# A change to a kernel

A Trainium2 kernel in raw Bass. Each change is traced through the code before it is run; then its result is given, and at the end why.

## The inputs

The reference program's inputs, by name, type and shape:

~~~text
x: float32 [2, 256, 128]
ctx_768: float32 [2, 512, 96]
L0_xattn_Wq: float32 [128, 1024]
L0_xattn_Wk: float32 [96, 1024]
L0_xattn_Wv: float32 [96, 1024]
L0_xattn_Wout: float32 [1024, 128]
L0_xattn_bout: float32 [128]
L0_ffn_Wg: float32 [128, 8]
L0_ffn_bg: float32 [8]
L0_ffn_We: float32 [8, 128, 128]
L0_ffn_be: float32 [8, 128]
L1_xattn_Wq: float32 [128, 128]
L1_xattn_bq: float32 [128]
L1_xattn_Wk: float32 [96, 128]
L1_xattn_bk: float32 [128]
L1_xattn_Wv: float32 [96, 128]
L1_xattn_bv: float32 [128]
L1_ffn_Wg: float32 [8, 128]
L1_ffn_W1: float32 [8, 512, 128]
L1_ffn_b1: float32 [8, 512]
L1_ffn_Wo: float32 [128, 256]
L1_ffn_bo: float32 [128]
L2_xattn_W_d2v: float32 [128, 96]
L2_xattn_b_d2v: float32 [128]
L2_xattn_W_img: float32 [128, 128]
L2_xattn_b_img: float32 [128]
L2_xattn_W_txt: float32 [128, 128]
L2_xattn_b_txt: float32 [128]
L2_xattn_W_att0: float32 [64, 128]
L2_xattn_b_att0: float32 [64]
L2_xattn_W_att1: float32 [64, 128]
L2_xattn_b_att1: float32 [64]
L2_xattn_W_f1: float32 [512, 256]
L2_xattn_b_f1: float32 [512]
L2_xattn_W_f2: float32 [128, 512]
L2_xattn_b_f2: float32 [128]
L2_ffn_sim_matrix: float32 [128, 16]
L2_ffn_gates: float32 [16]
L2_ffn_q_proj: float32 [16, 128, 128]
L2_ffn_k_proj: float32 [16, 128, 128]
L2_ffn_v_proj: float32 [16, 128, 128]
L2_ffn_o_proj: float32 [16, 128, 128]
L3_xattn_Wq: float32 [128, 128]
L3_xattn_bq: float32 [128]
L3_xattn_Wkv: float32 [256, 96]
L3_xattn_bkv: float32 [256]
L3_xattn_Wo: float32 [128, 128]
L3_xattn_bo: float32 [128]
L3_ffn_Wr: float32 [128, 8]
L3_ffn_W1: float32 [8, 128, 512]
L3_ffn_W3: float32 [8, 128, 512]
L3_ffn_W2: float32 [8, 512, 128]
~~~

## The kernel

This version passes the check below. Parts that the changes do not touch are left out, as marked.

~~~python
from contextlib import ExitStack
import concourse.bass as bass
from concourse import mybir
F32 = mybir.dt.float32
BF16 = mybir.dt.bfloat16
ALU = mybir.AluOpType
ACT = mybir.ActivationFunctionType
X = mybir.AxisListType.X
RMAX = bass.bass_isa.ReduceOp.max
P = 128
B = 2
D = 128
# ... lines 13 to 22 left out
        self.engine, self.semaphore = engine, semaphore
        self.base, self.step, self.turn, self.per = 0, 0, None, 0
# ... lines 25 to 33 left out
        self.base, self.step, self.turn, self.per = self.base + self.step, 0, turn, per
# ... lines 35 to 37 left out
def wide(ap, n):
    return ap.unsqueeze(2).broadcast_to([ap.shape[0], ap.shape[1], n])
def build(nc, i, out):
    with ExitStack() as ctx:
        def sb(name, shape, dt=F32):
            return ctx.enter_context(nc.sbuf_tensor(name, shape, dt))
        def sem(name):
            return ctx.enter_context(nc.semaphore(name))
        PS = ctx.enter_context(nc.psum_tensor("PS", [P, 8, 512], F32))
        def bank(b):
            return PS[:, b, :]
# ... lines 49 to 54 left out
        identb = sb("identb", [P, P], BF16)
# ... lines 56 to 61 left out
        room = sb("room", [P, 12288])
# ... lines 63 to 89 left out
        def const_pool(pool):
# ... lines 91 to 96 left out
            nc.gpsimd.tensor_copy(identb[:], ident[:]).then_inc(ident_done, 1)
# ... lines 98 to 102 left out
        def ln_stats_dve(dve, link, n, piece=0):
# ... lines 104 to 125 left out
        def ln_pool(pool, link, n, pieces=(0, 1)):
# ... lines 127 to 133 left out
        def warm_pe(b, count):
            for _ in range(count):
                nc.tensor.matmul(bank(b), identb[:], pick5[:, 0:4, :], start=True, stop=True)
        def ln_pe(pe, n, spare=None, piece=0):
# ... lines 138 to 140 left out
            for t in tiles:
# ... lines 142 to 145 left out
                if spare is not None:
                    warm_pe(spare, 1 if t < tiles[-1] else 3)
# ... lines 148 to 156 left out
        wqT = place(6144, [P, H0, D])
        wkT = place(7168, [P, H0, C])
        wvT = place(7936, [P, H0, C])
        A_all = place_weights(4096, [P, H0, C])
        M_all = place_weights(4864, [C, H0, D])
        A_head = sb("A_head", [P, C])
        T_head = place(8704, [C, N])
        probs = place(0, [P, 2, M])
        probsT = place(2048, [P, MT, N])
        mixT = place(9216, [C, N])
        neg_max = sb("neg_max", [P, T])
        row_sum = sb("row_sum", [P, T])
        row_inv = sb("row_inv", [P, T])
        bout = sb("bout", [P, D])
        l0_first_loaded = sem("l0_first_loaded")
        l0_qk_loaded = sem("l0_qk_loaded")
        l0_loaded = sem("l0_loaded")
        fold_turned = sem("fold_turned")
        fold_dve = sem("fold_dve")
        fold_act = sem("fold_act")
        l0_A = sem("l0_A")
        l0_query = sem("l0_query")
        l0_T = sem("l0_T")
        l0_first_query = sem("l0_first_query")
        l0_first_T = sem("l0_first_T")
        l0_scores = sem("l0_scores")
        l0_negmax = sem("l0_negmax")
        l0_probs = sem("l0_probs")
# ... lines 185 to 203 stand in the diff
                ins = nc.tensor.matmul(bank(4 + half)[:, q * P:q * P + C], wqT[:, h, :], wkT[:, h, :],
                                       start=True, stop=True)
            ins.then_inc(fold_turned, 1)
        def fold_M_pe(pe, half):
            for q in range(4):
                h = 4 * half + q
                ins = nc.tensor.matmul(bank(6 + half)[0:C, q * P:(q + 1) * P], wvT[:, h, :], wout[:, h, :],
                                       start=True, stop=True)
            ins.then_inc(fold_turned, 1)
        def fold_first_act(act):
            act.wait_ge(fold_turned, 1)
            act_copy(A_head[:], bank(3)[:, 0:C]).then_inc(l0_A, 1)
        def fold_A_copy(eng, copy, half, done):
            heads = slice(FOLD_HEADS[half][0], FOLD_HEADS[half][-1] + 1)
            eng.wait_ge(fold_turned, 2 + half)
            copy(A_all[:, heads, :], quarters(4 + half)[:, FOLD_HEADS[half][0] % 4:4, 0:C]).then_inc(done, 1)
        def fold_M_copy(eng, copy, half, done):
            eng.wait_ge(fold_turned, 4 + half)
            copy(M_all[:, 4 * half:4 * half + 4, :], quarters(6 + half)[0:C]).then_inc(done, 1)
        def at(g):
            return slice(g, g + 1) if isinstance(g, int) else bass.ds(g, 1)
        def act_copy(dst, src):
            return nc.scalar.activation(dst, src, ACT.Copy)
        def l0_scores_pe(pe, t):
            for half in range(2):
                ins = nc.tensor.matmul(bank(2 * (t % 2) + half), T_head[:, t * P:(t + 1) * P],
                                       ctxT[:, half * 512:(half + 1) * 512], start=True, stop=True)
            ins.then_inc(l0_scores, 1)
# ... lines 232 to 253 left out
        def l0_head_pe(pe, h, last):
# ... lines 255 to 264 left out
            if first:
                pe.wait_ge(fold_dve, 2)
                pe.wait_ge(fold_act, 2)
            if not last:
                l4_early_pe(pe, h, 2)
                l0_query_pe(pe, h + 1)
            l0_turn_pe(pe, h, 2)
            l0_mixed_pe(pe, h, 0)
            l0_turn_pe(pe, h, 3)
            if last:
                whole_max_turn_pe(pe, 2)
                l0_out_pe(pe, h, 0)
                l0_mixed_pe(pe, h, 1)
                whole_max_spread_pe(pe, 2)
                pe.wait_ge(l3_ones, 1)
                pe.wait_ge(l4_feat, 4)
                ln_pe(pe, 1, None, 0)
                l0_out_pe(pe, h, 1)
                return
            pe.wait_ge(l0_T, h + 2)
            l0_scores_pe(pe, 0)
            l0_mixed_pe(pe, h, 1)
            l0_scores_pe(pe, 1)
            pe.wait_ge(l0_mixT, h + 1)
            for t in range(T):
                ins = nc.tensor.matmul(bank(6)[:, t * P:(t + 1) * P], mixT[:, t * P:(t + 1) * P],
                                       M_all[:, at(h), :], start=True, stop=True)
            ins.then_inc(l0_headout, 1)
        def l0_out_pe(pe, h, half):
            pe.wait_ge(l0_mixT, h + half + 1)
            for t in (2 * half, 2 * half + 1):
                ins = nc.tensor.matmul(bank(half)[:, t * P:(t + 1) * P], mixT[:, t * P:(t + 1) * P], M_all[:, at(h), :],
# ... lines 297 to 317 stand in the diff
            for h in range(L0_LOOP, H0):
                l0_head_pe(pe, h, h == H0 - 1)
        def l0_max_dve(dve, link, h, t):
            dve.wait_ge(l0_scores, T * h + (t + 1))
            nc.vector.tensor_reduce(neg_max[:, t:t + 1], PS[:, 2 * (t % 2):2 * (t % 2) + 2, :],
                                    mybir.AxisListType.XY, ALU.max, negate=True).then_inc(l0_negmax, 1)
        def l0_turned_dve(dve, h, t):
            dve.wait_ge(l0_turned, 2 * T * h + (2 * t + 1))
            nc.vector.tensor_copy(probsT[:, 0:4, t * P:(t + 1) * P], quarters(4)).then_inc(l0_free_a, 1)
        def l0_head_dve(dve, link, h, last):
            for t in range(T):
                if t == T - 1:
                    l4_early_dve(dve, link, h, 1)
                l0_turned_dve(dve, h, t)
                if t == 0:
                    l4_early_dve(dve, link, h, 0)
                if t < T - 2:
                    l0_max_dve(dve, link, h, t + 2)
                if t == 0 and isinstance(h, int) and h == 0:
                    fold_M_copy(dve, nc.vector.tensor_copy, 0, fold_dve)
                    dve.wait_ge(l0_loaded, 16 * 4)
                    dve.wait_ge(ln_rows, T)
                    nc.vector.tensor_tensor(x[:], x[:], bout[:].unsqueeze(1).broadcast_to([P, T, D]), ALU.add).then_inc(l0_added, 1)
            dve.wait_ge(l0_probs, T * h + T)
            link(nc.vector.reciprocal(row_inv[:], row_sum[:]))
            if last:
                l0_add_dve(dve, h, 0)
                ln_stats_dve(dve, link, 1, 0)
                whole_max_dve(dve, 2)
                ln_rows_dve(dve, 1, 0)
                l4_early_dve(dve, link, h, 2)
                l0_add_dve(dve, h, 1)
                return
            l0_max_dve(dve, link, h + 1, 0)
            l4_early_dve(dve, link, h, 2)
            l0_max_dve(dve, link, h + 1, 1)
            dve.wait_ge(l0_headout, h + 1)
            dve.wait_ge(l0_added, h + 1)
            for t in range(T):
                ins = nc.vector.scalar_tensor_tensor(out=x[:, t, :], in0=quarters(6)[:, t, :], scalar=row_inv[:, t:t + 1],
                                                     in1=x[:, t, :], op0=ALU.mult, op1=ALU.add)
            ins.then_inc(l0_added, 1)
        def l0_add_dve(dve, h, half):
            dve.wait_ge(l0_headout, h + half + 1)
            dve.wait_ge(l0_added, h + 1)
            for t in (2 * half, 2 * half + 1):
                nc.vector.scalar_tensor_tensor(out=x[:, t, :], in0=quarters(half)[:, t, :], scalar=row_inv[:, t:t + 1],
# ... lines 365 to 373 stand in the diff
                link.enter(h - 1, 1)
                l0_head_dve(dve, link, h, False)
            link.leave(L0_LOOP - 1)
            for h in range(L0_LOOP, H0):
                l0_head_dve(dve, link, h, h == H0 - 1)
        def l0_exp_act(act, h, t):
            act.wait_ge(l0_negmax, T * h + (t + 1))
            nc.scalar.activation(probs[:, t % 2, :].rearrange("p (b k) -> p b k", b=2), PS[:, 2 * (t % 2):2 * (t % 2) + 2, :],
                                 ACT.Exp, bias=neg_max[:, t:t + 1],
                                 accum_out=row_sum[:, t:t + 1]).then_inc(l0_probs, 1)
        def l0_head_act(act, h, last):
            for t in range(T):
                act.wait_ge(l0_turned, 2 * T * h + (2 * t + 2))
                act_copy(probsT[:, 4:8, t * P:(t + 1) * P], quarters(5)).then_inc(l0_free_b, 1)
                if t == 0:
                    l4_early_act(act, h, 0)
                    l4_early_act(act, h, 1)
                if last and t == T - 2:
                    act.wait_ge(l0_mixed, 2 * h + 1)
                    act_copy(mixT[:, 0:N // 2], bank(6)[0:C, 0:N // 2]).then_inc(l0_mixT, 1)
                if t < T - 2:
                    l0_exp_act(act, h, t + 2)
                if t == 0 and isinstance(h, int) and h == 0:
                    fold_M_copy(act, act_copy, 1, fold_act)
                if t == 1 and not last:
                    act.wait_ge(l0_query, h + 2)
                    l0_T_act(act, 7, slice(0, N)).then_inc(l0_T, 1)
            if last:
                act.wait_ge(l0_mixed, 2 * h + 2)
                act_copy(mixT[:, N // 2:N], bank(6)[0:C, N // 2:N]).then_inc(l0_mixT, 1)
                return
            l0_exp_act(act, h + 1, 0)
            act.wait_ge(l0_mixed, 2 * h + 2)
            act_copy(mixT[:], bank(6)[0:C, :]).then_inc(l0_mixT, 1)
            l0_exp_act(act, h + 1, 1)
        def l0_T_act(act, b, cols):
            return nc.scalar.activation(T_head[:, cols], bank(b)[0:C, cols], ACT.Copy, scale=S0)
        def l0_act(act):
# ... lines 412 to 420 stand in the diff
            l0_head_act(act, 0, False)
            with act.Fori(1, L0_LOOP) as h:
                l0_head_act(act, h, False)
            for h in range(L0_LOOP, H0):
                l0_head_act(act, h, h == H0 - 1)
        def l0_pool(pool, link):
            pool.wait_ge(fold_dve, 1)
            pool.wait_ge(fold_act, 1)
            pool.wait_ge(l0_query, 1)
            nc.gpsimd.tensor_copy(A_head[:], A_all[:, 1, :]).then_inc(l0_A, 1)
            keys_pool()
            l4_const_pool()
            l5_const_pool(pool, link)
            l7_const_pool(pool, link)
            l0_A_pool(pool, 2)
            l1_centre_pool(pool, link)
            l0_A_pool(pool, 3)
            l3_centre_pool(pool, link)
            with pool.Fori(4, H0) as h:
                l0_A_pool(pool, h)
        def l0_A_pool(pool, h):
            pool.wait_ge(l0_query, h)
            nc.gpsimd.tensor_copy(A_head[:], A_all[:, at(h), :].rearrange("p a c -> p (a c)")).then_inc(l0_A, 1)
        NO_KEY = -3.0e38
        top8 = sb("top8", [P, T, 8])
        top_keys = sb("top_keys", [P, T, 8])
        logits = sb("logits", [P, T, 16])
        shifted = sb("shifted", [P, T, 16])
# ... lines 449 to 463 left out
        def top_dve(link, values, E, tiles=(0, T)):
# ... lines 465 to 467 left out
        def top2_dve(link, values, E, tiles=(0, T)):
# ... lines 469 to 473 left out
        def shift_dve(link, values, E, tiles=(0, T)):
            cut = slice(*tiles)
            nc.vector.tensor_tensor(shifted[:, cut, 0:E], values[:, cut, 0:E], top8[:, cut, 0:1].broadcast_to([P, tiles[1] - tiles[0], E]),
# ... lines 477 to 481 left out
        def weights_dve(link, E, eps_of_all=0.0, eps=0.0, among=None, tiles=(0, T)):
# ... lines 483 to 656 left out
        def l2_bias_pool(pool):
            pool.wait_ge(ln_rows, 3 * T)
            nc.gpsimd.tensor_tensor(x[:], x[:], bv2[:].unsqueeze(1).broadcast_to([P, T, D]), ALU.add).then_inc(l2_bias, 1)
# ... lines 660 to 682 left out
        def att_copy(eng, copy, n, t, keys):
            eng.wait_ge(att_turned, T * n + t + 1)
# ... lines 685 to 694 left out
        def l2_pe(pe):
            pe.wait_ge(l1_weighted, 2)
            warm_pe(2, 2)
# ... lines 698 to 700 left out
            warm_pe(7, 2)
# ... lines 702 to 707 left out
            warm_pe(7, 1)
# ... lines 709 to 714 left out
            warm_pe(7, 2)
# ... lines 716 to 826 left out
        def l3_pe(pe):
# ... lines 828 to 843 left out
            warm_pe(6, 3)
            l3_turn_pe(pe, 1)
            warm_pe(6, 3)
# ... lines 847 to 1100 left out
        def scale_dve(dve, link, n, weight, both_now=True):
# ... lines 1102 to 1109 left out
        def ints_dve(link, n, src, size, rows=P, work=None, at_word=0):
# ... lines 1111 to 1148 left out
        def l4_ctx_dve(dve):
            for l in range(2):
                dve.wait_ge(l4_ps, 7 + l)
                for copy in range(2):
                    nc.vector.scalar_tensor_tensor(
                        out=value4[:, l, :, 64 * copy:64 * (copy + 1)], in0=bank(4 + l).rearrange("p (k o) -> p k o", k=MT),
                        scalar=both[:, (2, 6)[l]:(2, 6)[l] + 1],
                        in1=ba4_rows[:, l, :].unsqueeze(1).broadcast_to([P, MT, 64]), op0=ALU.mult, op1=ALU.add).then_inc(l4_value, 1)
# ... lines 1157 to 1179 left out
        def l4_dve(dve, link):
# ... lines 1181 to 1225 left out
            link(nc.vector.tensor_tensor(x[:], x[:], bf24[:].unsqueeze(1).broadcast_to([P, T, D]), ALU.add))
# ... lines 1227 to 1235 left out
        def l4_pe(pe):
# ... lines 1237 to 1240 left out
            warm_pe(3, 6)
# ... lines 1242 to 1260 left out
            warm_pe(3, 5)
            whole_max_pe(pe, 4)
            warm_pe(3, 8)
# ... lines 1264 to 1268 left out
            warm_pe(5, 6)
            whole_max_pe(pe, 5)
            warm_pe(5, 10)
            pe.wait_ge(l4_feat, 11)
            for c in range(4):
                if c == 1:
                    warm_pe(5, 4)
# ... lines 1276 to 1319 left out
        pick5 = sb("pick5", [P, E5, P], BF16)
# ... lines 1321 to 1353 left out
        def l5_const_pool(pool, link):
            link(nc.gpsimd.memset(pick5[:], 0.0))
            for k in range(3):
                link(nc.gpsimd.affine_select(out=pick5[:], in_=pick5[:], compare_op=ALU.not_equal, fill=1.0, base=-E5 * k,
# ... lines 1358 to 1384 left out
        def l5_router_dve(dve, link):
# ... lines 1386 to 1393 left out
            link(nc.vector.tensor_tensor(logits[:], logits[:], gates5[:].unsqueeze(1).broadcast_to([P, T, E5]), ALU.subtract))
# ... lines 1395 to 1407 left out
        def l5_router_pe(pe):
# ... lines 1409 to 1414 left out
            warm_pe(3, 7)
# ... lines 1416 to 1424 left out
        def l5_weight_pe(pe, e):
            for t in range(T):
                ins = nc.tensor.matmul(bank(L5_WEIGHT_BANK[e])[:, t * P:(t + 1) * P], comb[:, t, e:e + 1].broadcast_to([P, P]), ident[:],
# ... lines 1428 to 1466 left out
        def l5_step_dve(dve, phase, n, source):
# ... lines 1468 to 1481 left out
            rows = source[:, half * K5:(half + 1) * K5].unsqueeze(1).broadcast_to([P, 2, K5])
# ... lines 1483 to 1529 left out
        def l5_qkv_copy(eng, copy, t):
            eng.wait_ge(l5_used[0], (L5_HALF[0], E5)[t // 2])
# ... lines 1532 to 1608 left out
        H6 = 16
        J6 = D // H6
        KT6 = MT // B
        R6 = 9 * J6
        TOP6 = 96
        F6 = 4
        G6 = 32
        S6_BANK = (3, 4, 6, 7)
        S6 = float(J6) ** -0.5
# ... lines 1618 to 1625 left out
        value6 = sb("value6", [P, MT, H6, J6])
        value_head = sb("value_head", [P, 2, MT, G6])
        sel6 = sb("sel6", [P, F6, 3, R6], BF16)
# ... lines 1629 to 1636 left out
        key6_stack = room2[0:TOP6 + 3, :].bitcast(BF16).rearrange("p (h n) -> p h n", h=H6)
        query6_stack = room[0:TOP6 + 3, 8192:12288].bitcast(BF16).rearrange("p (h n) -> p h n", h=H6)
# ... lines 1639 to 1641 left out
        o6_pairs = room[:, 4608:5120].rearrange("p (b u q g j) -> p u q g b j", b=B, u=2, q=H6 // 2, g=2)
        o6T = place(5120, [P, N])
        query6 = place_weights(4608, [P, N])
        q6_parts = weight_room[:, 5120:5888].bitcast(BF16).rearrange("p (a n) -> p a n", a=3)
# ... lines 1646 to 1648 left out
        l6_k_stack = sem("l6_k_stack")
# ... lines 1650 to 1653 left out
        l6_q_parts = sem("l6_q_parts")
        l6_q_stack = sem("l6_q_stack")
# ... lines 1656 to 1659 left out
        l6_max_rows = sem("l6_max_rows")
# ... lines 1661 to 1682 left out
        def l6_key_act(act):
# ... lines 1684 to 1686 left out
            for half in range(2):
                act.wait_ge(l6_v_ps, half + 1)
                act_copy(value6[:, 4 * half:4 * half + 4, :, :],
                         bank(half).rearrange("p (k h j) -> p k h j", k=4, j=J6)).then_inc(l6_v_raw, 1)
# ... lines 1691 to 1698 left out
        def l6_prepare_pool(pool, link):
            pool.wait_ge(late_loaded, 16 * 15)
            pool.wait_ge(l6_key, 1)
            pool.wait_ge(comb_rows, 1)
            split_parts(pool, nc.gpsimd, link, k6_parts, key6, l6_k_parts)
            pool.wait_ge(l6_v_raw, 2)
            bv = bkv6[:].rearrange("p (h s j) -> p s h j", s=2, j=J6)[:, 1]
            for k in range(MT):
                nc.gpsimd.tensor_tensor(value6[:, k, :, :], value6[:, k, :, :], bv, ALU.add).then_inc(l6_value, 1)
            link(nc.gpsimd.memset(value_head[:], 0.0))
            nc.gpsimd.memset(value_head[:, :, :, J6:J6 + 1], 1.0).then_inc(l6_value, 1)
            link(nc.gpsimd.memset(sel6[:], 0.0))
            for a in range(3):
                rows = sel6[:, :, a, 3 * J6 * a:3 * J6 * (a + 1)].rearrange("p h (b j) -> p h b j", j=J6)
                ins = nc.gpsimd.affine_select(out=rows, in_=rows, compare_op=ALU.not_equal, fill=1.0, base=0,
                                              pattern=[[-1, F6], [0, 3], [-F6, J6]], channel_multiplier=1)
            ins.then_inc(l6_value, 1)
        def l6_k_stack_sp(sp):
            sp.wait_ge(x_updated, 5 * T)
            sp.wait_ge(constants, 4)
            sp.dma_start(key6_stack[TOP6:TOP6 + 3, :, :], minusb[:].unsqueeze(1).broadcast_to([3, P, P])).then_inc(l6_k_stack, 16)
            zeros = comb5T[3 * E5:3 * E5 + TOP6 - R6, :].unsqueeze(1)
            sp.dma_start(key6_stack[R6:TOP6, :, :], zeros.broadcast_to([TOP6 - R6, H6 * M // N, N])).then_inc(l6_k_stack, 16)
            sp.wait_ge(l6_k_parts, 3)
            for a in range(3):
                for b in range(3):
                    r = (3 * a + b) * J6
                    sp.dma_start(key6_stack[r:r + J6, :, :], k6_parts[:, b, :]).then_inc(l6_k_stack, 16)
        def l6_sp(sp):
            sp.wait_ge(l6_k_stack, 16 * 11)
# ... lines 1729 to 1739 stand in the diff
            nc.tensor.matmul(bank(5)[:, cols], wq6T[:], xT[:, cols], start=True, stop=True).then_inc(l6_q_ps, 1)
        def l6_first_pe(pe, half):
            cols = slice(half * K5, (half + 1) * K5)
            pe.wait_ge(l6_value, MT + 2)
            if half == 1:
                pe.wait_ge(l6_first_copied, F6)
            for a in range(3):
                pe.wait_ge(l6_q_parts, 3 * half + a + 1)
                for h in range(F6):
                    ins = nc.tensor.matmul(bank(S6_BANK[h])[0:R6, cols], sel6[:, h, a, :], q6_parts[:, a, cols],
                                           start=(a == 0), stop=(a == 2))
                    if a == 2:
                        ins.then_inc(l6_q_ps, 1)
        def l6_first_act(act, half, h):
            cols = slice(half * K5, (half + 1) * K5)
            act.wait_ge(l6_q_ps, (F6 + 1) * half + h + 2)
            act_copy(query6_stack[0:R6, h, cols], bank(S6_BANK[h])[0:R6, cols]).then_inc(l6_first_copied, 1)
        FIRST6 = ((0, 0), (0, 1), (1, 0), (1, 1), (0, 2), (0, 3), (1, 2), (1, 3))
        def l6_first_rows_pe(pe, n):
            h, t = FIRST6[n]
            pe.wait_ge(l6_first_copied, F6 * (t // 2) + h + 1)
            if n >= 2:
                pe.wait_ge(l6_max, n - 1)
            b = t // 2
            nc.tensor.matmul(bank(t % 2), query6_stack[0:R6, h, t * P:(t + 1) * P], key6_stack[0:R6, h, b * KB:(b + 1) * KB],
                             start=True, stop=True).then_inc(l6_row_scores, 1)
        def l6_first_max_dve(dve, numbers):
            for n in numbers:
                h, t = FIRST6[n]
                dve.wait_ge(l6_row_scores, n + 1)
                nc.vector.tensor_reduce(max6[:, h, t:t + 1], bank(t % 2), X, ALU.max).then_inc(l6_max, 1)
        def l6_row_scores_pe(pe, h, t, free=True):
# ... lines 1772 to 1774 left out
            nc.tensor.matmul(bank(t % 2), query6_stack[0:R6, at(h), t * P:(t + 1) * P], key6_stack[0:R6, at(h), b * KB:(b + 1) * KB],
                             start=True, stop=True).then_inc(l6_row_scores, 1)
        def l6_turn_pe(pe, h):
            pe.wait_ge(l6_max_parts, h + 1)
            for t in range(T):
                ins = nc.tensor.transpose(bank(2).bitcast(BF16)[:, t * P:(t + 1) * P], max_parts[:, t, :], identb[:])
            ins.then_inc(l6_max_turned, 1)
        def l6_st_pe(pe, h, b, first=False):
            if b == 0:
                pe.wait_ge(l6_max_rows, h + 1)
            if not first:
                pe.wait_ge(l6_probs, 2 * h - (1 - b))
            for k in range(4):
                ins = nc.tensor.matmul(bank(3 + 2 * b + k // 2)[:, (k % 2) * K5:(k % 2 + 1) * K5],
                                       key6_stack[:, at(h), b * KB + k * P:b * KB + (k + 1) * P],
                                       query6_stack[:, at(h), b * K5:(b + 1) * K5], start=True, stop=True)
            ins.then_inc(l6_scores, 1)
        def l6_pv_pe(pe, h, side, ks):
            for k in ks:
                for b in range(B):
                    rows = slice((2 * side + b) * G6, (2 * side + b + 1) * G6)
                    ins = nc.tensor.matmul(bank(7)[rows, 0:K5], value_head[:, side, 4 * b + k, :],
                                           probs6[:, side, b, k * K5:(k + 1) * K5], start=(k == 0), stop=(k == 3))
            if 3 in ks:
                ins.then_inc(l6_o_ps, 1)
        def l6_o_turn_pe(pe, q):
            pe.wait_ge(l6_o_pair, q + 1)
            for u in range(2):
                ins = nc.tensor.transpose(bank(2)[:, 256 + u * P:256 + (u + 1) * P], o6_pair[:, u * P:(u + 1) * P], ident[:])
            ins.then_inc(l6_o_turned, 1)
        def l6_early_head_pe(pe, h, more):
            l6_st_pe(pe, h, 0)
            l6_st_pe(pe, h, 1)
            l6_row_scores_pe(pe, h + 2, 0)
            l6_row_scores_pe(pe, h + 2, 1)
            pe.wait_ge(l6_value_head, h)
            pe.wait_ge(l6_probs, 2 * h)
            l6_pv_pe(pe, h - 1, 1 - h % 2, (0, 1, 2, 3))
            l6_turn_pe(pe, h + 1)
# ... lines 1814 to 1820 stand in the diff
            l6_st_pe(pe, h, 1)
            if turn:
                if side == 0 and normed:
                    pe.wait_ge(l6_o_norm, q - 1)
                l6_turn_pe(pe, h + 1)
            if rows:
                l6_row_scores_pe(pe, h + 3, 0)
                l6_row_scores_pe(pe, h + 3, 1)
            pe.wait_ge(l6_value_head, h)
            pe.wait_ge(l6_probs, 2 * h)
            if side == 1:
                pe.wait_ge(l6_o_pair, q)
            l6_pv_pe(pe, h - 1, 1 - side, (0, 1, 2, 3))
            if side == 1:
                pe.wait_ge(l6_max_rows, h + (2 if turn else 1))
                l6_o_turn_pe(pe, q - 1)
            if rows:
                l6_row_scores_pe(pe, h + 3, 2)
                l6_row_scores_pe(pe, h + 3, 3)
        def l6_pe(pe):
            pe.wait_ge(x_updated, 6 * T)
            l6_first_pe(pe, 0)
            ln_pe(pe, 6, 2, 1)
            l6_query_pe(pe, 1)
# ... lines 1845 to 1866 stand in the diff
            l6_head_pe(pe, 3, 1, 1)
            with pe.Fori(2, H6 // 2 - 2) as q:
                l6_head_pe(pe, 2 * q, q, 0)
                l6_head_pe(pe, 2 * q + 1, q, 1)
            last = H6 // 2 - 1
            l6_head_pe(pe, H6 - 4, last - 1, 0)
            l6_head_pe(pe, H6 - 3, last - 1, 1, rows=False)
            l6_head_pe(pe, H6 - 2, last, 0, rows=False)
            l6_head_pe(pe, H6 - 1, last, 1, turn=False, rows=False)
            pe.wait_ge(l6_value_head, H6)
            pe.wait_ge(l6_probs, 2 * H6)
            l6_pv_pe(pe, H6 - 1, 1, (0, 1, 2, 3))
            pe.wait_ge(l6_o_norm, last)
            l6_o_turn_pe(pe, last)
            pe.wait_ge(l6_o_norm, last + 1)
            for t in range(T):
                nc.tensor.transpose(bank(S6_BANK[t])[:, 0:P], o6_norm[:, t, :], ident[:]).then_inc(l6_o_turned, 1)
            for t in range(T):
                pe.wait_ge(l6_copied[t % 2], t // 2 + 1)
                ins = nc.tensor.matmul(bank(5)[:, t * P:(t + 1) * P], o6T[:, t * P:(t + 1) * P], wo6T[:], start=True, stop=True)
            ins.then_inc(l6_y, 1)
        def l6_max_dve(dve, h, side, tiles=range(T)):
            if 0 in tiles:
                dve.wait_ge(l6_max_parts, h - 1)
            for t in tiles:
                dve.wait_ge(l6_row_scores, T * h + (t + 1))
                nc.vector.tensor_reduce(max6[:, side, t:t + 1], bank(t % 2), X, ALU.max).then_inc(l6_max, 1)
        def l6_rows_dve(dve, h):
            dve.wait_ge(l6_max_turned, h + 1)
            nc.vector.tensor_copy(query6_stack[TOP6:TOP6 + 3, at(h), :].rearrange("p a n -> p (a n)"),
                                  bank(2).bitcast(BF16)[TOP6:TOP6 + 3, 0:N]).then_inc(l6_max_rows, 1)
        def l6_norm_dve(dve, link, q):
            dve.wait_ge(l6_o_turned, q + 1)
            turned = bank(2)[:, 256:512].rearrange("p (u c i) -> p u c i", u=2, c=4)
            link(nc.vector.reciprocal(inv6[:], turned[:, :, :, J6]))
            for u in range(2):
                ins = nc.vector.tensor_tensor(o6_pairs[:, u, at(q)].rearrange("p a g b j -> p (a g) b j"),
                                              turned[:, u, :, 0:J6].rearrange("p (g b) j -> p g b j", g=2),
                                              inv6[:, u, :].rearrange("p (g b) -> p g b", g=2).unsqueeze(3).broadcast_to([P, 2, B, J6]),
                                              ALU.mult)
            ins.then_inc(l6_o_norm, 1)
        def l6_head_dve(dve, link, h, q, side, turn=True, rows=True):
            if turn:
                l6_rows_dve(dve, h + 1)
            if rows:
                l6_max_dve(dve, h + 3, 1 - side, tiles=(0, 1))
            if side == 1:
                l6_norm_dve(dve, link, q - 1)
            if rows:
                l6_max_dve(dve, h + 3, 1 - side, tiles=(2, 3))
        def l6_parts_dve(dve, link, half):
            cols = slice(half * K5, (half + 1) * K5)
            dve.wait_ge(l6_q_ps, (1, F6 + 2)[half])
            dve.wait_ge(late_loaded, 16 * 15)
            link(nc.vector.tensor_scalar(q6_parts[:, 0, cols], bank(5)[:, cols], bq6[:], None, ALU.add))
            dve.sem_inc(l6_q_parts, 1)
            link(nc.vector.scalar_tensor_tensor(out=query6[:, cols], in0=bank(5)[:, cols], scalar=bq6[:], in1=q6_parts[:, 0, cols],
                                                op0=ALU.add, op1=ALU.subtract))
            link(nc.vector.tensor_copy(q6_parts[:, 1, cols], query6[:, cols]))
# ... lines 1926 to 1934 stand in the diff
            for h in (1, 2):
                l6_max_dve(dve, h + 2, h % 2, tiles=(0, 1))
                l6_rows_dve(dve, h + 1)
                l6_max_dve(dve, h + 2, h % 2, tiles=(2, 3))
            l6_max_dve(dve, 5, 1)
            l6_head_dve(dve, link, 3, 1, 1)
            last = H6 // 2 - 1
            with dve.Fori(2, last - 1) as q:
                link.enter(q - 2, 1)
                l6_head_dve(dve, link, 2 * q, q, 0)
                l6_head_dve(dve, link, 2 * q + 1, q, 1)
            link.leave(last - 3)
            l6_head_dve(dve, link, H6 - 4, last - 1, 0)
            l6_head_dve(dve, link, H6 - 3, last - 1, 1, rows=False)
            l6_head_dve(dve, link, H6 - 2, last, 0, rows=False)
            l6_head_dve(dve, link, H6 - 1, last, 1, turn=False, rows=False)
            l6_norm_dve(dve, link, last)
            for t in (1, 3):
                l6_oT_copy(dve, nc.vector.tensor_copy, t)
            dve.wait_ge(l6_y, 1)
            dve.wait_ge(l6_value, MT + 3)
            for piece in range(2):
                for t in ln_pieces(7)[piece]:
                    nc.vector.tensor_tensor(x[:, t, :], x[:, t, :], quarters(5)[:, t, :], ALU.add).then_inc(x_updated, 1)
                ln_stats_dve(dve, link, 7, piece)
            for piece in range(2):
                ln_rows_dve(dve, 7, piece)
        def l6_oT_copy(eng, copy, t):
            eng.wait_ge(l6_o_turned, H6 // 2 + t + 1)
            copy(o6T[:, t * P:(t + 1) * P], bank(S6_BANK[t])[:, 0:P]).then_inc(l6_copied[t % 2], 1)
        def l6_head_act(act, h, q, side, probs_free=True, copy=True, turned=True):
            for b in range(B):
                act.wait_ge(l6_scores, 2 * h + (b + 1))
                if b == 0 and probs_free:
                    act.wait_ge(l6_o_ps, h - 1)
                nc.scalar.activation(probs6[:, side, b, :].rearrange("p (c n) -> p c n", c=2), PS[:, 3 + 2 * b:5 + 2 * b, :], ACT.Exp,
                                     scale=S6).then_inc(l6_probs, 1)
            if side == 0 and copy:
                l6_pair_act(act, q - 1, turned)
        def l6_pair_act(act, q, turned=True):
            act.wait_ge(l6_o_ps, 2 * q + 2)
            if turned:
                act.wait_ge(l6_o_turned, q)
            act_copy(o6_pair, bank(7)[:, 0:K5]).then_inc(l6_o_pair, 1)
        def l6_act(act):
            l6_first_act(act, 0, 0)
# ... lines 1981 to 1986 stand in the diff
            l6_head_act(act, 1, 0, 1, probs_free=False)
            l6_head_act(act, 2, 1, 0, turned=False)
            l6_head_act(act, 3, 1, 1)
            with act.Fori(2, H6 // 2) as q:
                l6_head_act(act, 2 * q, q, 0)
                l6_head_act(act, 2 * q + 1, q, 1)
            l6_pair_act(act, H6 // 2 - 1)
            for t in (0, 2):
                l6_oT_copy(act, act_copy, t)
        def l6_parts_pool(pool, link, h, side, turned=True):
            pool.wait_ge(l6_max, 6 if isinstance(h, int) and h == 0 else T * h + T)
            if turned:
                pool.wait_ge(l6_max_turned, h)
            link(nc.gpsimd.tensor_tensor(max_parts[:, :, TOP6], max6[:, side, :], zero6[:], ALU.add))
            link(nc.gpsimd.tensor_tensor(rest6[:], max6[:, side, :], max_parts[:, :, TOP6], ALU.subtract))
            link(nc.gpsimd.tensor_tensor(max_parts[:, :, TOP6 + 1], rest6[:], zero6[:], ALU.add))
            nc.gpsimd.tensor_tensor(max_parts[:, :, TOP6 + 2], rest6[:], max_parts[:, :, TOP6 + 1], ALU.subtract).then_inc(l6_max_parts, 1)
        def l6_value_pool(pool, h, side, free=True):
            if free:
                pool.wait_ge(l6_o_ps, h - 1)
            nc.gpsimd.tensor_copy(value_head[:, side, :, 0:J6], value6[:, :, at(h), :].rearrange("p k a j -> p k (a j)")).then_inc(l6_value_head, 1)
        def l6_pool(pool, link):
            pool.wait_ge(x_updated, 6 * T)
            link(nc.gpsimd.memset(zero6[:], 0.0))
            link(nc.gpsimd.memset(max_parts, 0.0))
            pool.wait_ge(l6_value, MT + 1)
            l6_value_pool(pool, 0, 0, free=False)
            l6_value_pool(pool, 1, 1, free=False)
            l6_parts_pool(pool, link, 0, 0, turned=False)
            pool.wait_ge(ln_rows, 7 * T)
            l6_parts_pool(pool, link, 1, 1)
            link(nc.gpsimd.tensor_tensor(x[:], x[:], bo6[:].unsqueeze(1).broadcast_to([P, T, D]), ALU.add))
# ... lines 2019 to 2021 left out
            with pool.Fori(1, H6 // 2 - 1) as q:
# ... lines 2023 to 2026 left out
            link.leave(H6 // 2 - 2)
            for side in range(2):
                l6_value_pool(pool, H6 - 2 + side, side)
# ... lines 2030 to 2079 left out
        def l7_first_loads_sp(sp):
            sp.wait_ge(x_updated, 6 * T)
            sp.wait_ge(l6_q_stack, 16 * 9)
# ... lines 2083 to 2106 left out
        def l7_router_pe(pe):
# ... lines 2108 to 2112 left out
            warm_pe(3, 9)
# ... lines 2114 to 2120 left out
        def l7_rows_pe(pe):
            pe.wait_ge(comb_parts, 2)
            for t in range(T):
                ins = nc.tensor.transpose(bank(5).bitcast(BF16)[0:3 * E5, t * P:(t + 1) * P], parts5[:, t, :], identb[:])
# ... lines 2125 to 2151 left out
        def l7_broad_pe(pe, e):
            nc.tensor.matmul(bank(5), pick5[:, at(E7 + e), :], comb5T[:], start=True, stop=True)
            nc.tensor.matmul(bank(6), pick5[:, at(e), :], comb5T[:], start=True, stop=True).then_inc(l7_broad, 1)
# ... lines 2155 to 2268 left out
        def l7_gather_dve(dve, e, first=False):
# ... lines 2270 to 2274 left out
            nc.vector.tensor_tensor(gather7, places7.unsqueeze(1).broadcast_to([P, T, CAP7]), place7[:, :, at(e)].broadcast_to([P, T, CAP7]),
# ... lines 2276 to 2311 left out
        def row(v, n):
            return v.unsqueeze(0).broadcast_to([n, v.shape[0]])
        block = ctx.enter_context(nc.Block())
        @block.sync
        def _(sp):
# ... lines 2317 to 2320 left out
            sp.dma_start(wqT[:, 1:H0, :], i["L0_WqT"][:, D:H0 * D].rearrange("p (h d) -> p h d", h=H0 - 1)).then_inc(l0_qk_loaded, 16)
            sp.dma_start(wkT[:, 1:H0, :], i["L0_WkT"][:, C:H0 * C].rearrange("p (h d) -> p h d", h=H0 - 1)).then_inc(l0_qk_loaded, 16)
# ... lines 2323 to 2333 left out
            sp.dma_start(bq2[:], i["L1_xattn_bq"].unsqueeze(1)).then_inc(early_loaded, 16)
            sp.dma_start(bk2[:], i["L1_xattn_bk"].unsqueeze(1)).then_inc(early_loaded, 16)
# ... lines 2336 to 2347 left out
            for l in range(2):
# ... lines 2349 to 2351 left out
                for copy in range(2):
                    sp.dma_start(ba4[64 * copy:64 * (copy + 1), l:l + 1], ba.unsqueeze(1)).then_inc(l4_ba, 16)
            sp.dma_start(bd4[:], i["L2_xattn_b_d2v"].unsqueeze(1)).then_inc(l4_loaded, 16)
            sp.dma_start(bi4[:], i["L2_xattn_b_img"].unsqueeze(1)).then_inc(l4_loaded, 16)
            sp.dma_start(bt4[:], i["L2_xattn_b_txt"].unsqueeze(1)).then_inc(l4_loaded, 16)
            for c in range(4):
                sp.dma_start(bf14[:, c:c + 1], i["L2_xattn_b_f1"][c * P:(c + 1) * P].unsqueeze(1)).then_inc(l4_loaded, 16)
# ... lines 2359 to 2369 left out
            sp.dma_start(bq6[:], i["L3_bq"].unsqueeze(1)).then_inc(late_loaded, 16)
            sp.dma_start(bk6[:], i["L3_bk"].unsqueeze(1)).then_inc(late_loaded, 16)
# ... lines 2372 to 2385 left out
        def _(pool):
# ... lines 2387 to 2417 left out
        def _(pe):
# ... lines 2419 to 2425 left out
            warm_pe(6, 8)
# ... lines 2427 to 2433 left out
            warm_pe(4, 6)
            l6_pe(pe)
            l7_numbers_pe(pe)
            warm_pe(7, 16)
            ln_pe(pe, 7, 0, 0)
            ln_pe(pe, 7, 0, 1)
            l7_router_pe(pe)
            l7_pe(pe)
        @block.scalar
        def _(act):
            fold_first_act(act)
            ln_act(act, 0, 0)
            l0_act(act)
            l1_act(act)
            l2_act(act)
            l3_act(act)
            l4_ctx_act(act)
            ln_act(act, 4, 1)
            l4_act(act)
            ln_act(act, 5, 0)
            ln_act(act, 5, 1)
            l6_key_act(act)
            gate_act(act, 5, E5)
            l5_act(act)
            ln_act(act, 6, 0)
            l6_act(act)
            ln_act(act, 7, 0)
            ln_act(act, 7, 1)
            l7_parts_act(act, 0)
            gate_act(act, 6, E7)
            l7_parts_act(act, 1)
            l7_act(act)
# ... lines 2466 to 2471 stand in the diff
            l2_dve(dve, link)
            l3_dve(dve, link)
            l4_dve(dve, link)
            l5_router_dve(dve, link)
            l5_dve(dve, link)
            ln_stats_dve(dve, link, 6, 1)
            l6_parts_dve(dve, link, 0)
            ln_rows_dve(dve, 6, 1)
            l6_dve(dve, link)
            l7_numbers_dve(dve, link)
            l7_router_dve(dve, link)
            l7_dve(dve)
def laid_out(np, inputs):
    out = {name: np.asarray(value) for name, value in inputs.items()}
    take = out.pop
    def turned_heads(w):
        return w.T.reshape(H0_HEADS, D, w.shape[0]).transpose(1, 0, 2).reshape(D, -1)
    H0_HEADS = 8
    out["L0_WqT"], out["L0_WkT"], out["L0_WvT"] = (turned_heads(take(f"L0_xattn_W{k}")) for k in "qkv")
    ctx = out["ctx_768"]
    out["ctxT"] = ctx.reshape(B, P, KB // P, C).transpose(3, 0, 2, 1).reshape(C, M)
    def with_bias(w, bias):
        return np.concatenate([bias.reshape(1, -1), w[1:]], axis=0)
    we = take("L0_ffn_We").transpose(2, 0, 1).reshape(D, -1)
    wg = take("L0_ffn_Wg")
    out["L0_We_b"], out["L0_We_first"] = with_bias(we, take("L0_ffn_be")), we[0]
    out["L0_Wg_b"], out["L0_Wg_first"] = with_bias(wg, take("L0_ffn_bg")), wg[0]
    w1 = take("L1_ffn_W1").transpose(2, 0, 1).reshape(D, -1)
# ... lines 2500 to 2531 left out
~~~

## The check

Each version is built for the chip and then run in the instruction-level simulator with its race detector on. The run must end, and the outputs must be finite and agree with the reference within bounds. A version can fail by a data race, a semaphore race, a deadlock, NaN or inf, wrong values, a read of memory that it has not written, or a refusal by the build. The simulator fills memory that was never written with NaN and refuses most reads of bytes that still belong to an earlier tile.

## Change 1, to the kernel above

~~~diff
--- before.py
+++ after.py
@@ -185,19 +185,22 @@
         l0_turned = sem("l0_turned")
         l0_free_a = sem("l0_free_a")
         l0_free_b = sem("l0_free_b")
+        warm_rows = sem("warm_rows")
         l0_mixed = sem("l0_mixed")
         l0_mixT = sem("l0_mixT")
         l0_headout = sem("l0_headout")
         l0_added = sem("l0_added")
         FOLD_HEADS = ((1, 2, 3), (4, 5, 6, 7))
+        def warm_rows_dve(dve):
+            nc.vector.memset(pick5[:, 0:4, :], 0.0).then_inc(warm_rows, 1)
         def fold_first_pe(pe):
+            pe.wait_ge(warm_rows, 1)
+            for _ in range(11):
+                nc.tensor.matmul(bank(5), pick5[:, 0, :], pick5[:, 0:4, :], start=True, stop=True)
             pe.wait_ge(ident_done, 4)
-            for _ in range(7):
-                nc.tensor.matmul(bank(5), identb[:], identb[:].unsqueeze(1).broadcast_to([P, 4, P]), start=True, stop=True)
             pe.wait_ge(l0_first_loaded, 16 * 2)
             nc.tensor.matmul(bank(3)[:, 0:C], wqT[:, 0, :], wkT[:, 0, :], start=True, stop=True).then_inc(fold_turned, 1)
-            for _ in range(2):
-                nc.tensor.matmul(bank(5), identb[:], identb[:].unsqueeze(1).broadcast_to([P, 4, P]), start=True, stop=True)
+            warm_pe(5, 2)
         def fold_A_pe(pe, half):
             for h in FOLD_HEADS[half]:
                 q = h % 4
@@ -297,21 +300,25 @@
                                        start=True, stop=True)
             ins.then_inc(l0_headout, 1)
         def l0_pe(pe):
+            warm_pe(5, 1)
             pe.wait_ge(ln_xT, ln_count(0, 0))
             pe.wait_ge(l0_A, 1)
             nc.tensor.matmul(bank(6)[0:C, 0:N // 2], A_head[:], xT[:, 0:N // 2], start=True, stop=True).then_inc(l0_first_query, 1)
-            pe.wait_ge(l0_qk_loaded, 16 * 2)
-            fold_A_pe(pe, 0)
             ln_pe(pe, 0, None, 1)
+            warm_pe(5, 1)
             pe.wait_ge(ctx_loaded, 16)
             pe.wait_ge(l0_first_T, 1)
             l0_scores_pe(pe, 0)
+            pe.wait_ge(l0_qk_loaded, 16 * 2)
+            fold_A_pe(pe, 0)
             fold_A_pe(pe, 1)
             l0_scores_pe(pe, 1)
             pe.wait_ge(ln_xT, ln_count(0))
             nc.tensor.matmul(bank(7)[0:C, N // 2:N], A_head[:], xT[:, N // 2:N], start=True, stop=True).then_inc(l0_query, 1)
             pe.wait_ge(l0_loaded, 16 * 4)
             fold_M_pe(pe, 0)
+            pe.wait_ge(fold_dve, 1)
+            pe.wait_ge(fold_act, 1)
             l0_head_pe(pe, 0, False)
             with pe.Fori(1, L0_LOOP) as h:
                 l0_head_pe(pe, h, False)
@@ -365,9 +372,9 @@
                                                in1=x[:, t, :], op0=ALU.mult, op1=ALU.add).then_inc(x_updated, 1)
         def l0_dve(dve, link):
             copy = nc.vector.tensor_copy
+            l0_max_dve(dve, link, 0, 0)
             fold_A_copy(dve, copy, 0, fold_dve)
             dve.sem_inc(l0_free_a, 1)
-            l0_max_dve(dve, link, 0, 0)
             l0_max_dve(dve, link, 0, 1)
             l0_head_dve(dve, link, 0, False)
             with dve.Fori(1, L0_LOOP) as h:
@@ -412,9 +419,9 @@
             act.wait_ge(l0_first_query, 1)
             l0_T_act(act, 6, slice(0, N // 2)).then_inc(l0_first_T, 1)
             ln_act(act, 0, 1)
+            l0_exp_act(act, 0, 0)
             fold_A_copy(act, act_copy, 1, fold_act)
             act.sem_inc(l0_free_b, 1)
-            l0_exp_act(act, 0, 0)
             act.wait_ge(l0_query, 1)
             l0_T_act(act, 7, slice(N // 2, N)).then_inc(l0_T, 1)
             l0_exp_act(act, 0, 1)
@@ -1729,11 +1736,14 @@
             sp.wait_ge(l5_scaled[1], E5)
             zeros = comb5T[3 * E5:3 * E5 + TOP6 - R6, :].unsqueeze(1)
             sp.dma_start(query6_stack[R6:TOP6, :, :], zeros.broadcast_to([TOP6 - R6, H6, N])).then_inc(l6_k_stack, 16)
-            for a in range(3):
-                sp.wait_ge(l6_q_parts, 3 + a + 1)
-                for b in range(3):
-                    r = (3 * a + b) * J6
-                    sp.dma_start(query6_stack[r:r + J6, F6:H6, :], q6_parts[F6 * J6:P, a, :]).then_inc(l6_q_stack, 16)
+            for a in (0, 2):
+                l6_q_stack_dma(sp, a)
+        def l6_q_stack_dma(eng, a):
+            eng.wait_ge(l6_k_stack, 16 * 11)
+            eng.wait_ge(l6_q_parts, 3 + a + 1)
+            for b in range(3):
+                r = (3 * a + b) * J6
+                eng.dma_start(query6_stack[r:r + J6, F6:H6, :], q6_parts[F6 * J6:P, a, :]).then_inc(l6_q_stack, 16)
         def l6_query_pe(pe, half):
             cols = slice(half * K5, (half + 1) * K5)
             pe.wait_ge(ln_xT, ln_count(6, half))
@@ -1814,7 +1824,9 @@
             l6_row_scores_pe(pe, h + 2, 2)
             l6_row_scores_pe(pe, h + 2, 3)
             if more:
+                pe.wait_ge(l6_max_rows, h + 2)
                 for t in range(T):
+                    warm_pe(2, (1, 2, 1, 1)[t])
                     l6_row_scores_pe(pe, h + 3, t)
         def l6_head_pe(pe, h, q, side, turn=True, rows=True, normed=True):
             l6_st_pe(pe, h, 0)
@@ -1845,22 +1857,20 @@
             pe.wait_ge(l6_k_stack, 16 * 11)
             l6_first_rows_pe(pe, 0)
             l6_first_rows_pe(pe, 1)
-            warm_pe(2, 2)
-            l6_first_rows_pe(pe, 2)
-            warm_pe(2, 2)
-            l6_first_rows_pe(pe, 3)
             l6_first_pe(pe, 1)
-            for n in range(4, 8):
+            for n in range(2, 8):
                 warm_pe(2, 2)
                 l6_first_rows_pe(pe, n)
             l6_turn_pe(pe, 0)
             pe.wait_ge(l6_first_copied, 2 * F6)
+            warm_pe(7, 4)
             pe.wait_ge(l6_k_stack, 16 * 12)
             l6_st_pe(pe, 0, 0, first=True)
             l6_st_pe(pe, 0, 1, first=True)
             l6_turn_pe(pe, 1)
             for t in range(T):
                 l6_row_scores_pe(pe, 2, t)
+                warm_pe(7, (0, 3, 1, 0)[t])
             l6_early_head_pe(pe, 1, False)
             pe.wait_ge(l6_q_stack, 16 * 9)
             l6_early_head_pe(pe, 2, True)
@@ -1926,9 +1936,8 @@
             dve.sem_inc(l6_q_parts, 1)
             nc.vector.tensor_tensor(q6_parts[:, 2, cols], query6[:, cols], q6_parts[:, 1, cols], ALU.subtract).then_inc(l6_q_parts, 1)
         def l6_dve(dve, link):
-            l6_first_max_dve(dve, (0, 1))
             l6_parts_dve(dve, link, 1)
-            l6_first_max_dve(dve, range(2, 8))
+            l6_first_max_dve(dve, range(8))
             l6_rows_dve(dve, 0)
             l6_rows_dve(dve, 1)
             l6_max_dve(dve, 2, 0)
@@ -1981,6 +1990,7 @@
             ln_act(act, 6, 1)
             for h in range(1, F6):
                 l6_first_act(act, 0, h)
+            l6_q_stack_dma(act, 1)
             for h in range(F6):
                 l6_first_act(act, 1, h)
             l6_head_act(act, 0, 0, 0, probs_free=False, copy=False)
@@ -2466,6 +2476,7 @@
         @block.vector
         def _(dve):
             link = Chain(dve, dve_chain)
+            warm_rows_dve(dve)
             ln_dve(dve, link, 0)
             l0_dve(dve, link)
             l1_dve(dve, link)
~~~

### Trace

1. Hunks in order:
 - New semaphore `warm_rows`; DVE memset of `pick5[:, 0:4, :]`; 11 warm matmuls into bank 5 before `ident_done`; the old identb warms replaced by `warm_pe(5, 2)`.
 - `l0_pe`: `warm_pe(5, 1)` twice; the `l0_qk_loaded` wait and `fold_A_pe(pe, 0)` (bank 4) moved behind `l0_scores_pe(pe, 0)`; new waits on `fold_dve` and `fold_act` before head 0.
 - `l0_dve`: `l0_max_dve(0, 0)` moved ahead of the bank 4 copy. `l0_act`: `l0_exp_act(0, 0)` ahead of the bank 5 copy.
 - `l6_sp`: query-stack DMAs for a = 0, 2 stay on SP; a = 1 goes to ACT.
 - `l6_early_head_pe`: wait on `l6_max_rows`, warms into bank 2.
 - `l6_pe`: first rows 2 and 3 moved behind `l6_first_pe(pe, 1)`; warms into bank 7.
 - `l6_dve`: `l6_parts_dve(1)` goes first. `l6_act`: the DMA call. DVE block: `warm_rows_dve`.

2. Who writes `pick5` before the first read? `warm_rows_dve` is first on DVE, zeroes columns 0:4 and increments on the memset itself. PE waits `warm_rows` 1 and reads only `pick5[:, 0, :]` and `pick5[:, 0:4, :]`. Operands are bf16 [P,P] and [P,512]; the output is 512 fp32, one bank. `pick5` comes from `sb`, so it has its own bytes. `warm_pe` also reads `identb`; it runs after `pe.wait_ge(ident_done, 4)`. No NaN reaches PE here.

3. Can Pool's later `memset(pick5[:], 0.0)` race with those reads? `l5_const_pool` follows `pool.wait_ge(l0_query, 1)`. That count comes from a matmul issued after all the early warms, and the Trainium skill's TensorE page says matmuls complete in program order. The DVE write is ordered too: `warm_rows`, then PE, then `l0_query`, then Pool.

4. Is bank 5 free for the two new warms in `l0_pe`? Its first reader is ACT's fold copy, which waits `fold_turned` 3, after both. The LN transposes' bank is unseen. The before-version bounds piece 1: scores use banks 0 to 3 and `fold_A_pe(pe, 1)` bank 5 before `ln_count(0)` is awaited, while `ln_act(0, 1)` may still read. So piece 1 is not in bank 5. Piece 0's bank is in left-out lines; no printed line makes it 5.

5. `fold_turned` counts: first = 1, half 0 = 2, half 1 = 3, M half 0 = 4. The issue order of these is unchanged, so the waits `2 + half` and `4 + half` still name the right groups. `fold_A_pe(0)` still follows its load wait; the scores ahead need only `ctx_loaded` and `l0_first_T`, and T_head columns 0:256 cover tiles 0 and 1.

6. `dve.sem_inc(l0_free_a, 1)` is a sequencer increment after the bank 4 copy. Does it prove that the copy ended? It does not. Before, the max of tile 0 came behind the copy, so its `l0_negmax`, then `l0_probs`, carried the order to PE's turn. That chain is now gone: max and exp precede the copies. The new `pe.wait_ge(fold_dve, 1)` and `pe.wait_ge(fold_act, 1)` sit before `l0_head_pe(pe, 0, False)`, and both counts are on the copies themselves. Turns into banks 4 and 5 are therefore ordered.

7. Does the new layer-0 order cycle? PE gives scores 1, folds 2 and 3, scores 2. DVE does max 0, copy (fold 2), max 1. ACT does `ln_act(0, 1)`, exp 0 (negmax 1), copy (fold 3), then waits `l0_query`. PE reaches `l0_query` after `ln_count(0)`, given before ACT's exp. PE then waits fold_dve 1 and fold_act 1, both reachable. No cycle. Exp 0 writes probs at words 0:2048 of `room`, clear of wqT (6144:7168) and wkT (7168:7936), which PE still reads.

8. ACT's query DMA: `q6_parts[32:128, 1, :]` to heads 4:16. The half 1 count of `l6_q_parts` is 4, 5, 6; a = 1 waits 5. The shapes are those of the old loop. Rows for a = 1 are 24:48, for SP 0:24 and 48:72, zeros 72:96; `l6_first_act` writes heads 0:4. All are disjoint. ACT issuing a plain same-dtype DMA is legal HWDGE.

9. ACT skips `l5_scaled[1]`. Could earlier bytes of `room` 8192:12288 still be in use? Parts of half 1 follow `l6_q_ps` 6 from PE, which passed `x_updated` 6 * T, the end of layer 5; `l6_k_stack` 176 covers the key-stack DMAs. ACT's own first copies write the same tensor under the same x ordering. The layer 5 users are left out, so this rests on the end of that layer.

10. Semaphores: `l6_q_stack` now has two issuers, yet the shown waits ask for all 144, so no partial mixture satisfies one. ACT's wait for 176 on `l6_k_stack` cannot be met by the twelfth DMA, as SP issues that only after 176.

11. Layer 6 order. PE: first half 0, query 1 (q_ps 6), rows 0 and 1, then half 1 awaiting first_copied 4 and q_parts 4 to 6. DVE: parts 1 needs only q_ps 6, then maxima 0 to 7. ACT: copies 1 to 3 of half 0 (count 4), then the DMA at q_parts 5, then copies awaiting q_ps 7 to 10. Rows n = 2 waits l6_max 1, n = 7 waits 6; DVE supplies them. Does ACT's stall on k_stack 11 hold up anything that k_stack needs? The shown key DMAs depend on Pool's k_parts, `constants` 4 and x_updated 5 * T, all earlier. No cycle.

12. Banks in the first rows: n = 2 overwrites bank 0 after max 1, n = 3 bank 1 after max 2. `l6_first_pe(1)` uses banks 3, 4, 6, 7 after all half 0 copies. Rows 2 and 3 read columns 0:256 of head 1, while ACT writes 256:512.

13. `warm_pe(7, 4)` follows `l6_first_copied` 8, so ACT's last read of bank 7 is done. The 0, 3, 1, 0 warms around head 2's rows precede the first pv in `l6_early_head_pe(1)`; scores use 3 to 6. The pv groups restart with `start=(k == 0)` per quadrant, so warm leftovers do not add in.

14. Bank 2 in early head 2: turn(3) gives max_turned 4; DVE's `l6_rows_dve(3)` gives max_rows 4, and PE waits h + 2 = 4 before the warms. DVE reaches it after maxima (4,0), (4,1), whose rows PE has already issued; Pool's parts(3) needs l6_max 16, also past. The upper half of bank 2 is first filled by o_turn(0) in head 3, later. Early head 1 has `more=False`, so no warms and no wait.

15. One more semaphore is allocated; the total cannot be formed from the shown lines. No SBUF is added.

16. Weighing: the riskiest change is the loss of the max/exp chain behind the two sequencer increments, closed by the new fold_dve and fold_act waits. Next is the bank 2 warm, closed by `pe.wait_ge(l6_max_rows, h + 2)`. What stays open is in unseen lines: the bank of LN piece 0 and the old users of the query stack. The forecast is a pass.

Verdict before the run: it passes the check (chance of passing: 86 in 100).

### Result

The version passed the check. It also gave the right result on a Trainium2 chip.

## Why change 1 passed

A near version failed with a data race:

~~~text
RaceCondition: Single-core race (core 0)
WRITE(room) without proper synchronization with prior op READ(room) that updates l6_k_stack to 144, but this WRITE only waited on l6_k_stack >= 0. Both are SDMA packets (numbered per (queue, engine) ring, over the whole run, in the order their producers registered them): prior is packets on HWDGE queue of SP (qSPDynamicHW) engines 0,1,2,3,4,5,6,7 (#84 on engine 0); current is packets on HWDGE queue of Activation (qActDynamicHW) engines 0,1,2,3,4,5,6,7 (#0 on engine 0): different DMA queues, and nothing but a waited semaphore orders packets across queues. Remedy: wait the earlier DMA's semaphor [cut]
[cut]
~~~

From that version to this one:

~~~diff
--- before.py
+++ after.py
@@ -1740,4 +1740,5 @@
                 l6_q_stack_dma(sp, a)
         def l6_q_stack_dma(eng, a):
+            eng.wait_ge(l6_k_stack, 16 * 11)
             eng.wait_ge(l6_q_parts, 3 + a + 1)
             for b in range(3):
@@ -1862,6 +1863,6 @@
                 l6_first_rows_pe(pe, n)
             l6_turn_pe(pe, 0)
+            pe.wait_ge(l6_first_copied, 2 * F6)
             warm_pe(7, 4)
-            pe.wait_ge(l6_first_copied, 2 * F6)
             pe.wait_ge(l6_k_stack, 16 * 12)
             l6_st_pe(pe, 0, 0, first=True)
~~~

The riskiest spot is the third of the query-stack loads now issued by `l6_q_stack_dma(act, 1)`. It writes `query6_stack`, which is `room[0:TOP6 + 3, 8192:12288]`. Before, SP issued it after `sp.wait_ge(l6_k_stack, 16 * 11)`. ACT does not inherit that wait. The line that restores it is `eng.wait_ge(l6_k_stack, 16 * 11)` in the helper.

The near version lacked it. Its message pairs ACT's first DMA packets, writing `room`, with an SP DMA that reads `room` and takes `l6_k_stack` to 144. Counting 16 each, that is the ninth DMA: `minusb`, the zeros, six for a = 0 and 1, then a = 2, b = 0, whose source is `k6_parts[:, b, :]`. Hence `k6_parts` likely lies under the query stack; its placement is not printed. `l6_q_parts` orders the source `q6_parts`, not that older read. The eleven key-stack DMAs total 176, and SP issues the twelfth only after its own wait for 176, so reaching 176 proves all eleven reads done. The message and the Trainium skill's DMA page give the rule: nothing but a waited completion semaphore orders DMAs across queues.

The near diff also moves `pe.wait_ge(l6_first_copied, 2 * F6)` ahead of `warm_pe(7, 4)`. The message does not concern it, but the move is needed too: n = 7 is head 1, tile 3, so `l6_first_rows_pe(pe, 7)` waits only for 4 + 1 + 1 = 6, while ACT's last read of bank 7 is the eighth copy. Step 13 rests on this order.

The trace in hindsight. The forecast was right. Steps 8 to 10 decided it, but only partly: step 9 says the 176 wait "covers the key-stack DMAs" without asking what those DMAs read, so the reads of `room` under the query stack were never named.

Step 7 is false in "Exp 0 writes probs at words 0:2048": tile 0 writes `probs[:, 0, :]`, words 0:1024; the whole buffer is 0:2048. Its conclusion stands.

Steps 4 and 9 rested on left-out lines: the LN bank and the layer 5 users of the query stack. The pass reports no conflict on either in the simulator; the chip run gave the right result but does not prove their order.

To carry over. When a DMA moves from one issuing engine to another, list every wait that stood before it on the old engine, and check which of them protected earlier DMA reads of the destination bytes as well as the new source.
